# A change to a kernel

A Trainium2 kernel in Tile for eight cores. Each change is traced through the code before it is run; then its result is given, and at the end why.

## The inputs

From the reference program:

~~~python
kernel_name = 'mk_vit_tower_d1_tok_img1024_r4_2ecd1b'
~~~

The reference program's inputs, by name, type and shape, before any split over the cores:

~~~text
x: bfloat16 [32, 96, 96, 3]
L0_tok_W_proj: bfloat16 [256, 768]
L0_tok_b_proj: bfloat16 [256]
L0_tok_pos_emb: bfloat16 [36, 256]
L0_attn_Wq: bfloat16 [256, 256]
L0_attn_Wk: bfloat16 [256, 256]
L0_attn_Wv: bfloat16 [256, 256]
L0_attn_Wo: bfloat16 [256, 256]
L0_ffn_gate_w: bfloat16 [8, 256]
L0_ffn_w1: bfloat16 [8, 256, 704]
L0_ffn_w2: bfloat16 [8, 704, 256]
L0_ffn_w3: bfloat16 [8, 256, 704]
L0_ffn_sw1: bfloat16 [256, 384]
L0_ffn_sw2: bfloat16 [384, 256]
L0_ffn_sw3: bfloat16 [256, 384]
~~~

## The kernel

This version passes the check below. Lines that stand in the diff are not repeated here, as marked.

~~~python
import numpy as np
import ml_dtypes
import concourse.bass as bass
import concourse.tile as tile
from concourse import mybir
from concourse.kernels.custom_comms.mesh import tile_mesh_allgather_device
ACT = mybir.ActivationFunctionType
ALU = mybir.AluOpType
AX = mybir.AxisListType
# ... lines 10 to 33 stand in the diff
    n = p % 64
    blk("MASK")[:, 0:36] = (n[:, None] <= np.arange(36)[None, :]) & (n[:, None] < 36)
    k = np.arange(72)
    blk("TRI")[:72] = (k[:, None] < k[None, :]) - 256.0 * np.eye(72)
    blk("ONE")[:72] = 1.0
    blk("IOTA")[:] = np.repeat(np.arange(64), 4)[None, :] - 256.0
    blk("PAR")[:, 0] = np.where((p // 16) % 2 == 0, 0.25, 0.0)
    blk("PAR")[:, 1] = np.where((p // 16) % 2 == 1, 0.25, 0.0)
    for i in range(2):
# ... lines 43 to 78 stand in the diff
        gn = sp.tile([8, 256], BF, name="gn")
        P.dma_start(out=gn[:], in_=ins["L0_ffn_gate_w"][:, :])
        sw1 = wp.tile([128, 2, 384], BF, name="sw1")
        sw3 = wp.tile([128, 2, 384], BF, name="sw3")
        sw2 = wp.tile([128, 3, 256], BF, name="sw2")
# ... lines 84 to 89 stand in the diff
            b = wp.tile([128, 2, 768], BF, name=f"w3_{e}")
            c = wp.tile([128, 6, 256], BF, name=f"w2_{e}")
            P.memset(a[:, :, 704:768], 0.0)
            P.memset(b[:, :, 704:768], 0.0)
            P.memset(c[64:128, 5, :], 0.0)
            nc.sync.dma_start(out=a[:, :, 0:704], in_=ins["L0_ffn_w1"][e].rearrange("(t p) k -> p t k", p=128))
            nc.sync.dma_start(out=b[:, :, 0:704], in_=ins["L0_ffn_w3"][e].rearrange("(t p) k -> p t k", p=128))
            nc.sync.dma_start(out=c[:, 0:5, :], in_=ins["L0_ffn_w2"][e, 0:640].rearrange("(t p) k -> p t k", p=128))
            nc.sync.dma_start(out=c[0:64, 5, :], in_=ins["L0_ffn_w2"][e, 640:704])
            w1.append(a); w3.append(b); w2.append(c)
        def K(n, rows=slice(0, 128), cols=None):
            lo, hi = C[n]
# ... lines 102 to 132 stand in the diff
            t = ps()
# ... lines 134 to 197 stand in the diff
        dg = sp.tile([128, 2, 72], F32, name="dg")
        V.tensor_scalar(out=ve[:], in0=sm[:, 0:2], scalar1=1e-5, scalar2=None, op0=ALU.add)
# ... lines 200 to 261 stand in the diff
                        im = g * 2 + i
# ... lines 263 to 310 stand in the diff
                T.matmul(lg[0:72, g * 8:(g + 1) * 8], lhsT=h2b[:, k, g * 72:(g + 1) * 72], rhs=gT[:, k, :], start=(k == 0), stop=(k == 1), skip_group_check=True)
# ... lines 312 to 324 stand in the diff
        T.matmul(pq[0:72, 8:16], lhsT=tri, rhs=mk[:, 1, :], start=True, stop=False, skip_group_check=True)
# ... lines 326 to 414 stand in the diff
            a = ps()
            b = ps()
            for w, t in ((w1[e], a), (w3[e], b)):
                for j in range(6):
                    for k in range(2):
                        T.matmul(t[:, j * 64:(j + 1) * 64], lhsT=w[:, k, j * 128:(j + 1) * 128], rhs=xg[:, e // 4, k, e % 4, :], start=(k == 0), stop=(k == 1))
            sg = rp.tile([128, 432], BF, tag="sil", name="sg")
            gg = rp.tile([128, 432], BF, tag="gg", name="gg")
# ... lines 423 to 428 stand in the diff
                for i in range(2):
                    T.matmul(y[i * 64:(i + 1) * 64, 0:256], lhsT=gl[2 * pr + i][:, j * 64:(j + 1) * 64], rhs=w2[2 * pr + i][:, j, :], start=(j == 0), stop=(j == 5), skip_group_check=True)
            S.activation(out=ysb[:, pr, :], in_=y[:, 0:256], func=ACT.Copy, scale=ws[:, pr:pr + 1])
# ... lines 432 to 442 stand in the diff
        nc.sync.dma_start(out=of[:, 0:8, :], in_=ev[:, 0:8, :])
        nc.scalar.dma_start(out=of[:, 8:16, :], in_=ev[:, 8:16, :])
~~~

## The check

Each version is built for the chip and then run in the instruction-level simulator with its race detector on. The run must end, and the outputs must be finite and agree with the reference within bounds. A version can fail by a data race, a semaphore race, a deadlock, NaN or inf, wrong values, a read of memory that it has not written, or a refusal by the build. The simulator fills memory that was never written with NaN and refuses most reads of bytes that still belong to an earlier tile. Tile gives a tile its slot at its first write; tiles of one tag take their slots in the order in which the code first writes them, while other ready work may be reordered; a deadlock over slots is found when the kernel is built.

## Change 1, to the kernel above

~~~diff
--- before.py
+++ after.py
@@ -10,24 +10,21 @@
 BF = mybir.dt.bfloat16
 F32 = mybir.dt.float32
 ALL = ("core_a", "core_b", "hbm")
-_W = dict(ID=128, CC0=256, CC1=256, SEL=144, MASK=64, TRI=72, ONE=72, IOTA=256, PAR=2, SELP=72, C256=1, PAD=1)
-C = {}
+_WA = dict(ID=128)
+_WB = dict(SEL=144, MASK=64, TRI=72, ONE=72, IOTA=256, PAR=2, SELP=72, C256=1, PAD=1)
+C = {"ID": (0, 128)}
 _o = 0
-for _k, _v in _W.items():
+for _k, _v in _WB.items():
     C[_k] = (_o, _o + _v)
     _o += _v
-C_END = _o
+CB_END = _o
 def input_shard_spec():
     return {"x": (ALL, None, None, None)}
 def _consts():
-    c = np.zeros((128, C_END), np.float32)
+    c = np.zeros((128, CB_END), np.float32)
     def blk(n):
         return c[:, C[n][0]:C[n][1]]
     p = np.arange(128)
-    blk("ID")[:] = np.eye(128)
-    cc = np.eye(256) - 1.0 / 256
-    blk("CC0")[:] = cc[:128]
-    blk("CC1")[:] = cc[128:]
     for n in range(36):
         blk("SEL")[n] = (np.arange(144) % 36 == n)
     blk("SEL")[36] = 1.0
@@ -43,36 +40,45 @@
         for n in range(36):
             blk("SELP")[i * 64 + n, i * 36 + n] = 1.0
     blk("C256")[:] = 1.0 / 256
-    return c.astype(ml_dtypes.bfloat16)
+    return np.eye(128).astype(ml_dtypes.bfloat16), c.astype(ml_dtypes.bfloat16)
 def kernel(tc, ins, outs):
     nc = tc.nc
     V, S, P, T = nc.vector, nc.scalar, nc.gpsimd, nc.tensor
     out = outs[0]
-    cdram = nc.inline_tensor(_consts(), name="kconsts")
+    ca, cb_ = _consts()
+    cdA = nc.inline_tensor(ca, name="kconsta")
+    cdB = nc.inline_tensor(cb_, name="kconstb")
     with (
         tc.sbuf_pool(name="wts", bufs=1) as wp,
         tc.sbuf_pool(name="act", bufs=1) as sp,
         tc.sbuf_pool(name="rot", bufs=3) as rp,
         tc.psum_pool(name="hps", bufs=1) as hp,
-        tc.psum_pool(name="ps", bufs=6) as pp,
+        tc.psum_pool(name="ps", bufs=5) as pp,
     ):
         def ps(dt=F32):
             return pp.tile([128, 512 if dt == F32 else 1024], dt, tag="ps", name="ps")
         zer = sp.tile([128, 512], BF, name="zer")
         V.memset(zer[:], 0.0)
+        cst = {}
         wpn = sp.tile([128, 2, 768], BF, name="wpn")
         nc.sync.dma_start(out=wpn[:], in_=ins["L0_tok_W_proj"].rearrange("(t p) k -> p t k", p=128))
-        cst = sp.tile([128, C_END], BF, name="cst")
-        nc.scalar.dma_start(out=cst[:], in_=cdram[:, :])
+        idt = sp.tile([128, 128], BF, name="idt")
+        nc.scalar.dma_start(out=idt[:], in_=cdA[:, :])
         xt = sp.tile([72, 2, 768], BF, name="xt")
         xr = ins["x"].rearrange("b (h p) (w q) c -> w (b h) p (q c)", p=16, q=16)
         for w in (0, 3, 1, 4, 2, 5):
             (nc.sync if w < 3 else P).dma_start(
                 out=xt[(w % 3) * 24:(w % 3) * 24 + 24, w // 3, :].rearrange("a (p q) -> a p q", p=16), in_=xr[w])
         wn = {}
-        for n in "qkvo":
+        for n in "kqvo":
             wn[n] = sp.tile([128, 2, 256], BF, name=f"wn{n}")
-            nc.scalar.dma_start(out=wn[n][:], in_=ins[f"L0_attn_W{n}"].rearrange("(t p) k -> p t k", p=128))
+        cst = sp.tile([128, CB_END], BF, name="cst")
+        ld = lambda n: nc.sync.dma_start(out=wn[n][:], in_=ins[f"L0_attn_W{n}"].rearrange("(t p) k -> p t k", p=128))
+        ld("k")
+        ld("q")
+        ld("v")
+        nc.sync.dma_start(out=cst[:], in_=cdB[:, :])
+        ld("o")
         pos = sp.tile([37, 256], BF, name="pos")
         P.dma_start(out=pos[0:36, :], in_=ins["L0_tok_pos_emb"][:, :])
         P.dma_start(out=pos[36:37, :], in_=ins["L0_tok_b_proj"].rearrange("(a d) -> a d", a=1))
@@ -84,6 +90,18 @@
         nc.sync.dma_start(out=sw1[:], in_=ins["L0_ffn_sw1"].rearrange("(t p) k -> p t k", p=128))
         nc.sync.dma_start(out=sw3[:], in_=ins["L0_ffn_sw3"].rearrange("(t p) k -> p t k", p=128))
         nc.sync.dma_start(out=sw2[:], in_=ins["L0_ffn_sw2"].rearrange("(t p) k -> p t k", p=128))
+        hcb = sp.tile([128, 2, 172], BF, name="hcb")
+        sq1 = sp.tile([128, 2, 172], BF, name="sq1")
+        kT = sp.tile([128, 2, 172], BF, name="kT")
+        aa = sp.tile([128, 4, 8, 64], BF, name="aa")
+        va = sp.tile([128, 2, 16, 17], BF, name="va")
+        onesf = sp.tile([128, 128], F32, name="onesf")
+        orow = sp.tile([1, 256], BF, name="orow")
+        P.memset(aa[:, :, :, 36:64], 0.0)
+        P.memset(va[:, :, :, 16:17], 1.0)
+        P.memset(orow[:], 1.0)
+        mhalf = sp.tile([128, 2], F32, name="mhalf")
+        P.memset(mhalf[:], -0.5)
         w1, w3, w2 = [], [], []
         for e in range(8):
             a = wp.tile([128, 2, 768], BF, name=f"w1_{e}")
@@ -102,31 +120,31 @@
             if cols is not None:
                 lo, hi = lo + cols[0], lo + cols[1]
             return cst[rows, lo:hi]
-        ident = K("ID")
+        ident = idt[:, :]
         eps = sp.tile([128, 1], F32, name="eps")
         V.memset(eps[:], 1.0)
         dmy = sp.tile([128, 1], F32, name="dmy")
         S.activation(out=dmy[:], in_=eps[:], func=ACT.Sqrt)
-        onesf = sp.tile([128, 128], F32, name="onesf")
         V.memset(onesf[:], 1.0)
-        hcb = sp.tile([128, 2, 172], BF, name="hcb")
-        sq1 = sp.tile([128, 2, 172], BF, name="sq1")
-        kT = sp.tile([128, 2, 172], BF, name="kT")
-        aa = sp.tile([128, 4, 8, 64], BF, name="aa")
-        va = sp.tile([128, 2, 16, 17], BF, name="va")
         for t in (hcb, sq1, kT):
             V.memset(t[:, :, 144:172], 0.0)
-        V.memset(aa[:, :, :, 36:64], 0.0)
-        V.memset(va[:, :, :, 16:17], 1.0)
-        hT = hp.tile([128, 512], F32, name="hT")
+        hT = [hp.tile([128, 512], F32, name=f"hT{d}") for d in range(2)]
         hN = hp.tile([72, 2, 256], F32, name="hN")
-        T.matmul(hT[:, :], lhsT=zer[:, 0:128], rhs=zer[:, :], start=True, stop=False, skip_group_check=True)
+        mrow = hT[1][0:1, 144:288]
+        T.matmul(hT[0][:, :], lhsT=zer[:, 0:128], rhs=zer[:, :], start=True, stop=False, skip_group_check=True)
+        T.matmul(hT[1][:, :], lhsT=zer[:, 0:128], rhs=zer[:, :], start=True, stop=False, skip_group_check=True)
         T.matmul(hN[:].rearrange("p a b -> p (a b)"), lhsT=zer[:, 0:72], rhs=zer[:, :], start=True, stop=False, skip_group_check=True)
         wm = ps()
         for _ in range(6):
-            T.matmul(wm[:, :], lhsT=zer[:, 0:128], rhs=zer[:, :], start=True, stop=True)
+            T.matmul(wm[:, 0:256], lhsT=zer[:, 0:128], rhs=zer[:, 0:256], start=True, stop=True)
         def acc(o, lhsT, rhs):
             T.matmul(o, lhsT=lhsT, rhs=rhs, start=False, stop=False, skip_group_check=True)
+        cc = sp.tile([128, 2, 256], BF, name="cc")
+        c256 = sp.tile([128, 1], BF, name="c256")
+        V.memset(c256[:], 1.0 / 256)
+        V.memset(cc[:], -1.0 / 256)
+        for e in range(2):
+            V.tensor_scalar(out=cc[:, e, e * 128:(e + 1) * 128], in0=ident, scalar1=-1.0 / 256, scalar2=None, op0=ALU.add)
         wpT = sp.tile([128, 6, 256], BF, name="wpT")
         wpm = sp.tile([128, 8], BF, name="wpm")
         for kk in range(3):
@@ -134,64 +152,62 @@
             for j in range(2):
                 k = kk * 2 + j
                 for e in range(2):
-                    T.matmul(t[:, j * 256:(j + 1) * 256], lhsT=wpn[:, e, k * 128:(k + 1) * 128], rhs=K(f"CC{e}"), start=(e == 0), stop=(e == 1))
+                    T.matmul(t[:, j * 256:(j + 1) * 256], lhsT=wpn[:, e, k * 128:(k + 1) * 128], rhs=cc[:, e, :], start=(e == 0), stop=(e == 1))
             o = wpT[:, kk * 2:kk * 2 + 2, :].rearrange("p a b -> p (a b)")
             if kk == 1:
                 V.tensor_copy(out=o, in_=t[:, :])
             else:
                 S.copy(out=o, in_=t[:, :])
         xT = sp.tile([128, 6, 144], BF, name="xT")
-        t = ps(BF)
-        for g in range(2):
-            for k in range(6):
-                T.transpose(t[:, k * 144 + g * 72:k * 144 + g * 72 + 72], xt[:, g, k * 128:(k + 1) * 128], ident[0:72, 0:72])
         for hf in range(2):
+            t = ps(BF)
+            for g in range(2):
+                for j in range(3):
+                    T.transpose(t[:, j * 144 + g * 72:j * 144 + g * 72 + 72], xt[:, g, (hf * 3 + j) * 128:(hf * 3 + j + 1) * 128], ident[0:72, 0:72])
             o = xT[:, hf * 3:hf * 3 + 3, :].rearrange("p k (a w) -> p k a w", w=6)
-            i = t[:, hf * 432:(hf + 1) * 432].rearrange("p (k w a) -> p k a w", k=3, w=6)
+            i = t[:, 0:432].rearrange("p (k w a) -> p k a w", k=3, w=6)
             if hf == 0:
                 V.tensor_copy(out=o, in_=i)
             else:
                 S.copy(out=o, in_=i)
+        wT = {}
+        for i, n in enumerate("kqv"):
+            wT[n] = sp.tile([128, 2, 256], BF, name=f"wT{n}")
+            t = ps(BF)
+            for k in range(2):
+                for e in range(2):
+                    T.transpose(t[:, k * 256 + e * 128: k * 256 + e * 128 + 128], wn[n][:, e, k * 128:(k + 1) * 128], ident)
+            o = wT[n][:].rearrange("p a b -> p (a b)")
+            if i == 1:
+                S.copy(out=o, in_=t[:, 0:512])
+            else:
+                V.tensor_copy(out=o, in_=t[:, 0:512])
+        for k in range(6):
+            for d in range(2):
+                acc(hT[d][:, 0:144], wpT[:, k, d * 128:(d + 1) * 128], xT[:, k, :])
         psf = sp.tile([37, 1], F32, name="psf")
         posc = sp.tile([37, 256], BF, name="posc")
         posm = sp.tile([37, 1], BF, name="posm")
         V.tensor_reduce(out=psf[:], in_=pos[:], axis=AX.X, op=ALU.add)
         V.tensor_scalar(out=psf[:], in0=psf[:], scalar1=1.0 / 256, scalar2=None, op0=ALU.mult)
         V.tensor_scalar(out=posc[:], in0=pos[:], scalar1=psf[:, 0:1], scalar2=None, op0=ALU.subtract)
-        V.tensor_copy(out=posm[:], in_=psf[:])
         for d in range(2):
-            for k in range(6):
-                acc(hT[:, d * 144:(d + 1) * 144], wpT[:, k, d * 128:(d + 1) * 128], xT[:, k, :])
-            acc(hT[:, d * 144:(d + 1) * 144], posc[:, d * 128:(d + 1) * 128], K("SEL", slice(0, 37)))
-        wT = {}
-        for i, n in enumerate("qkv"):
-            wT[n] = sp.tile([128, 2, 256], BF, name=f"wT{n}")
-            t = ps(BF)
-            for k in range(2):
-                for e in range(2):
-                    T.transpose(t[:, k * 256 + e * 128: k * 256 + e * 128 + 128], wn[n][:, e, k * 128:(k + 1) * 128], ident)
-            o = wT[n][:].rearrange("p a b -> p (a b)")
-            if i == 0:
-                S.copy(out=o, in_=t[:, 0:512])
-            else:
-                V.tensor_copy(out=o, in_=t[:, 0:512])
-        hTv = hT[:, 0:288].rearrange("p (a b) -> p a b", a=2)
-        V.tensor_copy(out=hcb[:, :, 0:144], in_=hTv)
-        S.activation(out=sq1[:, :, 0:144], in_=hTv, func=ACT.Square)
-        tk, tq, tv = ps(), ps(), ps()
+            acc(hT[d][:, 0:144], posc[:, d * 128:(d + 1) * 128], K("SEL", slice(0, 37)))
+        S.copy(out=hcb[:, 0, 0:144], in_=hT[0][:, 0:144])
+        V.tensor_copy(out=hcb[:, 1, 0:144], in_=hT[1][:, 0:144])
+        S.activation(out=sq1[:, 0, 0:144], in_=hcb[:, 0, 0:144], func=ACT.Square)
+        V.tensor_tensor(out=sq1[:, 1, 0:144], in0=hcb[:, 1, 0:144], in1=hcb[:, 1, 0:144], op=ALU.mult)
+        tk, tq = ps(), ps()
         for tt, n in ((tk, "k"), (tq, "q")):
             for d in range(2):
                 for k in range(2):
                     T.matmul(tt[:, d * 144:(d + 1) * 144], lhsT=wT[n][:, k, d * 128:(d + 1) * 128], rhs=hcb[:, k, 0:144], start=(k == 0), stop=(k == 1))
-        sm = ps()
-        for g in range(2):
-            for i in range(2):
-                for k in range(2):
-                    T.matmul(sm[i * 64:(i + 1) * 64, g:g + 1], lhsT=sq1[:, k, (g * 2 + i) * 36:(g * 2 + i) * 36 + 64], rhs=K("C256"), start=(k == 0), stop=(k == 1), skip_group_check=True)
-        for g in range(2):
-            for k in range(2):
-                for i in range(2):
-                    T.matmul(tv[i * 64:(i + 1) * 64, g * 256:(g + 1) * 256], lhsT=hcb[:, k, (g * 2 + i) * 36:(g * 2 + i) * 36 + 64], rhs=wT["v"][:, k, :], start=(k == 0), stop=(k == 1), skip_group_check=True)
+            if n == "k":
+                sm = ps()
+                for g in range(2):
+                    for k in range(2):
+                        for i in range(2):
+                            T.matmul(sm[i * 64:(i + 1) * 64, g:g + 1], lhsT=sq1[:, k, (g * 2 + i) * 36:(g * 2 + i) * 36 + 64], rhs=c256[:], start=(k == 0), stop=(k == 1), skip_group_check=True)
         ve = sp.tile([128, 2], F32, name="ve")
         rc = sp.tile([128, 2], F32, name="rc")
         rn = sp.tile([128, 2], F32, name="rn")
@@ -200,62 +216,40 @@
         V.reciprocal(out=rc[:], in_=ve[:])
         for g in range(2):
             V.tensor_scalar(out=dg[:, g, :], in0=K("SELP"), scalar1=rc[:, g:g + 1], scalar2=None, op0=ALU.mult)
+        qr = sp.tile([128, 2, 2, 144], BF, name="qr")
+        qT = sp.tile([128, 2, 2, 144], BF, name="qT")
+        kr = sp.tile([128, 2, 144], BF, name="kr")
+        parf = sp.tile([128, 2], F32, name="parf")
+        P.tensor_copy(out=parf[:], in_=K("PAR"))
+        tqv = tq[:, 0:288].rearrange("p (a b) -> p a b", a=2)
+        S.copy(out=kr[:].rearrange("p a b -> p (a b)"), in_=tk[:, 0:288])
+        S.activation(out=qr[:, :, 0, :], in_=tqv, func=ACT.Copy, scale=parf[:, 0:1])
         bc = ps()
         for g in range(2):
             T.matmul(bc[:, g * 72:(g + 1) * 72], lhsT=onesf[:], rhs=dg[:, g, :], start=True, stop=True)
+        tv = ps()
+        for g in range(2):
+            for k in range(2):
+                for i in range(2):
+                    T.matmul(tv[i * 64:(i + 1) * 64, g * 256:(g + 1) * 256], lhsT=hcb[:, k, (g * 2 + i) * 36:(g * 2 + i) * 36 + 64], rhs=wT["v"][:, k, :], start=(k == 0), stop=(k == 1), skip_group_check=True)
+        V.tensor_scalar(out=qr[:, :, 1, :], in0=tqv, scalar1=parf[:, 1:2], scalar2=None, op0=ALU.mult)
         rb = sp.tile([128, 144], BF, name="rb")
         S.activation(out=rb[:], in_=bc[:, 0:144], func=ACT.Sqrt)
         S.activation(out=rn[:], in_=rc[:], func=ACT.Sqrt)
-        parf = sp.tile([128, 2], F32, name="parf")
-        V.tensor_copy(out=parf[:], in_=K("PAR"))
-        qr = sp.tile([128, 2, 2, 144], BF, name="qr")
-        qT = sp.tile([128, 2, 2, 144], BF, name="qT")
-        kr = sp.tile([128, 2, 144], BF, name="kr")
-        tqv = tq[:, 0:288].rearrange("p (a b) -> p a b", a=2)
-        S.copy(out=kr[:].rearrange("p a b -> p (a b)"), in_=tk[:, 0:288])
-        S.activation(out=qr[:, :, 0, :], in_=tqv, func=ACT.Copy, scale=parf[:, 0:1])
-        V.tensor_scalar(out=qr[:, :, 1, :], in0=tqv, scalar1=parf[:, 1:2], scalar2=None, op0=ALU.mult)
         V.tensor_tensor(out=kT[:, :, 0:144], in0=kr[:], in1=rb[:].unsqueeze(1).broadcast_to([128, 2, 144]), op=ALU.mult)
         V.tensor_tensor(out=qT[:].rearrange("p a b c -> p (a b) c"), in0=qr[:].rearrange("p a b c -> p (a b) c"),
                         in1=rb[:].unsqueeze(1).broadcast_to([128, 4, 144]), op=ALU.mult)
-        for g in range(2):
-            o = va[:, g, :, 0:16]
-            i = tv[:, g * 256:(g + 1) * 256].rearrange("p (h d) -> p h d", h=16)
-            if g == 0:
-                S.activation(out=o, in_=i, func=ACT.Copy, scale=rn[:, 0:1])
-            else:
-                V.tensor_scalar(out=o, in0=i, scalar1=rn[:, 1:2], scalar2=None, op0=ALU.mult)
-        t = ps()
-        for k in range(6):
-            for e in range(2):
-                T.matmul(t[:, k:k + 1], lhsT=wpn[:, e, k * 128:(k + 1) * 128], rhs=K("C256"), start=(e == 0), stop=(e == 1), skip_group_check=True)
-        t2 = t
-        V.tensor_copy(out=wpm[:, 0:6], in_=t2[:, 0:6])
-        for g in range(2):
+        def hn_x(g):
             for k in range(6):
                 acc(hN[:, g, :], xT[:, k, g * 72:(g + 1) * 72], wpT[:, k, :])
-                acc(hT[0:72, 288 + g:289 + g], xT[:, k, g * 72:(g + 1) * 72], wpm[:, k:k + 1])
             acc(hN[:, g, :], K("SEL", slice(0, 37), (0, 72)), posc[:, :])
-            acc(hT[0:72, 288 + g:289 + g], K("SEL", slice(0, 37), (0, 72)), posm[:, :])
-        woT = sp.tile([128, 2, 256], BF, name="woT")
-        t = ps()
-        for k in range(2):
-            for e in range(2):
-                T.matmul(t[:, k * 256:(k + 1) * 256], lhsT=wn["o"][:, e, k * 128:(k + 1) * 128], rhs=K(f"CC{e}"), start=(e == 0), stop=(e == 1))
-        V.tensor_copy(out=woT[:].rearrange("p a b -> p (a b)"), in_=t[:, :])
-        gT = sp.tile([128, 2, 8], BF, name="gT")
-        t = ps()
-        tb = ps(BF)
-        for k in range(2):
-            T.transpose(tb[:, k * 8:k * 8 + 8], gn[:, k * 128:(k + 1) * 128], ident[0:8, 0:8])
-            for e in range(2):
-                T.matmul(t[:, 64 + k:65 + k], lhsT=wn["o"][:, e, k * 128:(k + 1) * 128], rhs=K("C256"), start=(e == 0), stop=(e == 1), skip_group_check=True)
-        V.tensor_copy(out=gT[:].rearrange("p a b -> p (a b)"), in_=tb[:, 0:16])
-        V.tensor_copy(out=wpm[:, 6:8], in_=t[:, 64:66])
+        hn_x(0)
         sqa = sp.tile([128, 4, 288], BF, name="sqa")
         mk36 = K("MASK", cols=(0, 36)).unsqueeze(1).broadcast_to([128, 8, 36])
+        st = []
         for rg in range(4):
             t = ps()
+            st.append(t)
             for g in range(2):
                 for d in range(2):
                     for i in range(2):
@@ -263,48 +257,73 @@
                         T.matmul(t[i * 64:(i + 1) * 64, (g * 2 + d) * 72:(g * 2 + d + 1) * 72].rearrange("p (a b) -> p a b", a=2),
                                  lhsT=kT[rg * 32:(rg + 1) * 32, d, im * 36:im * 36 + 64],
                                  rhs=qT[rg * 32:(rg + 1) * 32, d, :, im * 36:im * 36 + 36], start=True, stop=True, skip_group_check=True)
-            if rg == 1:
-                V.scalar_tensor_tensor(out=sqa[:, rg, :].rearrange("p (a q) -> p a q", a=8), in0=t[:, 0:288].rearrange("p (a q) -> p a q", a=8),
+        for rg in (0, 3, 1, 2):
+            t = st[rg]
+            v = sqa[:, rg, :].rearrange("p (a q) -> p a q", a=8)
+            if rg == 3:
+                V.scalar_tensor_tensor(out=v, in0=t[:, 0:288].rearrange("p (a q) -> p a q", a=8),
                                        scalar=1.0, in1=mk36, op0=ALU.add, op1=ALU.mult)
-                v = sqa[:, rg, :].rearrange("p (a q) -> p a q", a=8)
                 V.tensor_tensor(out=aa[:, rg, :, 0:36], in0=v, in1=v, op=ALU.mult)
             else:
                 S.activation(out=sqa[:, rg, :], in_=t[:, 0:288], func=ACT.Square, bias=1.0)
-                V.tensor_tensor(out=aa[:, rg, :, 0:36], in0=sqa[:, rg, :].rearrange("p (a q) -> p a q", a=8), in1=mk36, op=ALU.mult)
+                V.tensor_tensor(out=aa[:, rg, :, 0:36], in0=v, in1=mk36, op=ALU.mult)
+            if rg == 0:
+                S.activation(out=va[:, 0, :, 0:16], in_=tv[:, 0:256].rearrange("p (h d) -> p h d", h=16), func=ACT.Copy, scale=rn[:, 0:1])
+                V.tensor_scalar(out=va[:, 1, :, 0:16], in0=tv[:, 256:512].rearrange("p (h d) -> p h d", h=16), scalar1=rn[:, 1:2], scalar2=None, op0=ALU.mult)
+        S.activation(out=dmy[:], in_=sqa[:, 2, 0:1], func=ACT.Silu)
         yv = sp.tile([128, 2, 256], BF, name="yv")
         zz = sp.tile([128, 2, 16], F32, name="zz")
         zr = sp.tile([128, 2, 16], F32, name="zr")
         yT = sp.tile([128, 2, 144], BF, name="yT")
-        ty = ps(BF)
+        ov = []
         for g in range(2):
             o = ps()
-            ov = o[:, 0:272].rearrange("p (h d) -> p h d", h=16)
+            ov.append(o[:, 0:272].rearrange("p (h d) -> p h d", h=16))
             for i in range(2):
                 r = slice(i * 64, (i + 1) * 64)
                 T.matmul(o[r, 0:272], lhsT=K("MASK", r), rhs=va[r, g, :, :].rearrange("p h d -> p (h d)"), start=True, stop=False, skip_group_check=True)
-            for hd in range(16):
-                for i in range(2):
-                    r = slice(i * 64, (i + 1) * 64)
-                    d, rg, par = hd // 8, (hd % 8) // 2, hd % 2
-                    T.matmul(ov[r, hd, :], lhsT=aa[r, rg, g * 4 + d * 2 + par, :], rhs=va[r, g, hd, :],
-                             start=False, stop=True, skip_group_check=True)
-            V.tensor_scalar(out=zz[:, g, :], in0=ov[:, :, 16], scalar1=2e-6, scalar2=None, op0=ALU.add)
+            for rg in (0, 3, 1, 2):
+                for d in range(2):
+                    for par in range(2):
+                        for i in range(2):
+                            r = slice(i * 64, (i + 1) * 64)
+                            hd = d * 8 + rg * 2 + par
+                            T.matmul(ov[g][r, hd, :], lhsT=aa[r, rg, g * 4 + d * 2 + par, :], rhs=va[r, g, hd, :],
+                                     start=False, stop=True, skip_group_check=True)
+        for g in range(2):
+            V.tensor_scalar(out=zz[:, g, :], in0=ov[g][:, :, 16], scalar1=2e-6, scalar2=None, op0=ALU.add)
             V.reciprocal(out=zr[:, g, :], in_=zz[:, g, :])
-            V.tensor_tensor(out=yv[:, g, :].rearrange("p (h d) -> p h d", h=16), in0=ov[:, :, 0:16],
+            V.tensor_tensor(out=yv[:, g, :].rearrange("p (h d) -> p h d", h=16), in0=ov[g][:, :, 0:16],
                             in1=zr[:, g, :].unsqueeze(2).broadcast_to([128, 16, 16]), op=ALU.mult)
+        woT = sp.tile([128, 2, 256], BF, name="woT")
+        t = ps()
+        for k in range(2):
+            for e in range(2):
+                T.matmul(t[:, k * 256:(k + 1) * 256], lhsT=wn["o"][:, e, k * 128:(k + 1) * 128], rhs=cc[:, e, :], start=(e == 0), stop=(e == 1))
+        S.copy(out=woT[:].rearrange("p a b -> p (a b)"), in_=t[:, :])
+        gT = sp.tile([128, 2, 8], BF, name="gT")
+        tb = ps(BF)
+        for k in range(2):
+            T.transpose(tb[:, k * 8:k * 8 + 8], gn[:, k * 128:(k + 1) * 128], ident[0:8, 0:8])
+        S.copy(out=gT[:].rearrange("p a b -> p (a b)"), in_=tb[:, 0:16])
+        hn_x(1)
+        ty = ps(BF)
+        for g in range(2):
             for k in range(2):
                 T.transpose(ty[:, k * 256 + g * 128:k * 256 + g * 128 + 128], yv[:, g, k * 128:(k + 1) * 128], ident)
         S.copy(out=yT[:].rearrange("p k (a b) -> p k a b", a=4), in_=ty[:, 0:512].rearrange("p (k a b) -> p k a b", k=2, a=4)[:, :, :, 0:36])
         for d in range(2):
             for k in range(2):
-                acc(hT[:, d * 144:(d + 1) * 144], woT[:, k, d * 128:(d + 1) * 128], yT[:, k, :])
+                acc(hT[d][:, 0:144], woT[:, k, d * 128:(d + 1) * 128], yT[:, k, :])
+        for g in range(2):
+            for k in range(2):
+                acc(hN[:, g, :], yT[:, k, g * 72:(g + 1) * 72], woT[:, k, :])
         h2b = sp.tile([128, 2, 144], BF, name="h2b")
         sq2 = sp.tile([128, 2, 144], BF, name="sq2")
-        V.tensor_copy(out=h2b[:], in_=hTv)
-        S.activation(out=sq2[:], in_=hTv, func=ACT.Square)
-        for g in range(2):
-            for k in range(2):
-                acc(hN[:, g, :], yT[:, k, g * 72:(g + 1) * 72], woT[:, k, :])
+        S.copy(out=h2b[:, 0, :], in_=hT[0][:, 0:144])
+        V.tensor_copy(out=h2b[:, 1, :], in_=hT[1][:, 0:144])
+        S.activation(out=sq2[:, 0, :], in_=h2b[:, 0, :], func=ACT.Square)
+        V.tensor_tensor(out=sq2[:, 1, :], in0=h2b[:, 1, :], in1=h2b[:, 1, :], op=ALU.mult)
         lg = ps()
         for g in range(2):
             for k in range(2):
@@ -312,13 +331,19 @@
         v2 = ps()
         for g in range(2):
             for k in range(2):
-                T.matmul(v2[0:72, g:g + 1], lhsT=sq2[:, k, g * 72:(g + 1) * 72], rhs=K("C256"), start=(k == 0), stop=(k == 1), skip_group_check=True)
+                T.matmul(v2[0:72, g:g + 1], lhsT=sq2[:, k, g * 72:(g + 1) * 72], rhs=c256[:], start=(k == 0), stop=(k == 1), skip_group_check=True)
+        v2e = sp.tile([72, 2], F32, name="v2e")
+        rs2 = sp.tile([72, 2], F32, name="rs2")
+        rsh = sp.tile([72, 2], F32, name="rsh")
         m8 = sp.tile([72, 2, 8], F32, name="m8")
         mk = sp.tile([72, 2, 8], BF, name="mk")
         lgv = lg[0:72, 0:16].rearrange("p (a b) -> p a b", a=2)
         for g in range(2):
             V.max(out=m8[:, g, :], in_=lgv[:, g, :])
         V.tensor_tensor(out=mk[:], in0=lgv, in1=m8[:, :, 1:2].broadcast_to([72, 2, 8]), op=ALU.is_ge)
+        V.tensor_scalar(out=v2e[:], in0=v2[0:72, 0:2], scalar1=1e-5, scalar2=None, op0=ALU.add)
+        P.tensor_tensor(out=rs2[:], in0=v2e[:], in1=mhalf[0:72, :], op=ALU.pow)
+        P.tensor_scalar(out=rsh[:], in0=rs2[:], scalar1=0.5, scalar2=None, op0=ALU.mult)
         pq = ps()
         tri, one = K("TRI", slice(0, 72)), K("ONE", slice(0, 72))
         T.matmul(pq[0:72, 0:8], lhsT=tri, rhs=mk[:, 0, :], start=True, stop=True, skip_group_check=True)
@@ -326,89 +351,46 @@
         T.matmul(pq[0:72, 8:16], lhsT=one, rhs=mk[:, 0, :], start=False, stop=True, skip_group_check=True)
         pm = sp.tile([72, 2, 8], BF, name="pm")
         V.tensor_copy(out=pm[:].rearrange("p a b -> p (a b)"), in_=pq[0:72, 0:16])
-        v2e = sp.tile([72, 2], F32, name="v2e")
-        rc2 = sp.tile([72, 2], F32, name="rc2")
-        rs2 = sp.tile([72, 2], F32, name="rs2")
-        rsh = sp.tile([72, 2], F32, name="rsh")
-        V.tensor_scalar(out=v2e[:], in0=v2[0:72, 0:2], scalar1=1e-5, scalar2=None, op0=ALU.add)
-        V.reciprocal(out=rc2[:], in_=v2e[:])
-        S.activation(out=rs2[:], in_=rc2[:], func=ACT.Sqrt)
-        S.activation(out=rsh[:], in_=rc2[:], func=ACT.Sqrt, scale=0.25)
-        S.activation(out=dmy[:], in_=rsh[0:1, 0:1].broadcast_to([1, 1]) if False else eps[:], func=ACT.Silu)
+        lgs = sp.tile([72, 2, 8], F32, name="lgs")
+        V.tensor_tensor(out=lgs[:], in0=lgv, in1=m8[:, :, 0:1].broadcast_to([72, 2, 8]), op=ALU.subtract)
         x2 = sp.tile([72, 2, 256], BF, name="x2")
-        S.activation(out=x2[:, 0, :], in_=hN[:, 0, :], func=ACT.Copy, scale=rs2[:, 0:1])
-        V.tensor_scalar(out=x2[:, 1, :], in0=hN[:, 1, :], scalar1=rs2[:, 1:2], scalar2=None, op0=ALU.mult)
+        for g in range(2):
+            S.activation(out=x2[:, g, :], in_=hN[:, g, :], func=ACT.Copy, scale=rs2[:, g:g + 1])
         oh = sp.tile([72, 2, 2, 64, 4], BF, name="oh")
         io = K("IOTA", slice(0, 72)).rearrange("p (s e) -> p s e", e=4)
-        xg = sp.tile([128, 2, 2, 4, 64], BF, name="xg")
         for hf in range(2):
             for g in range(2):
                 V.tensor_tensor(out=oh[:, hf, g, :, :], in0=pm[:, g, hf * 4:hf * 4 + 4].unsqueeze(1).broadcast_to([72, 64, 4]),
                                 in1=io, op=ALU.is_equal)
-            t = ps()
+        x2T = sp.tile([128, 2, 144], BF, name="x2T")
+        t = ps(BF)
+        for g in range(2):
+            for k in range(2):
+                T.transpose(t[:, k * 144 + g * 72:k * 144 + g * 72 + 72], x2[:, g, k * 128:(k + 1) * 128], ident[0:72, 0:72])
+        S.copy(out=x2T[:].rearrange("p a b -> p (a b)"), in_=t[:, 0:288])
+        xg = sp.tile([128, 2, 2, 4, 64], BF, name="xg")
+        def gather(hf):
             for d in range(2):
+                t = ps()
                 for g in range(2):
-                    T.matmul(t[:, d * 256:(d + 1) * 256], lhsT=x2[:, g, d * 128:(d + 1) * 128], rhs=oh[:, hf, g, :, :].rearrange("p s e -> p (s e)"), start=(g == 0), stop=(g == 1))
-            for d in range(2):
-                i = t[:, d * 256:(d + 1) * 256].rearrange("p (s e) -> p e s", e=4)
+                    T.matmul(t[:, 0:256], lhsT=x2[:, g, d * 128:(d + 1) * 128], rhs=oh[:, hf, g, :, :].rearrange("p s e -> p (s e)"), start=(g == 0), stop=(g == 1))
+                i = t[:, 0:256].rearrange("p (s e) -> p e s", e=4)
                 if d == 0:
                     S.copy(out=xg[:, hf, d, :, :], in_=i)
                 else:
                     V.tensor_copy(out=xg[:, hf, d, :, :], in_=i)
-        x2T = sp.tile([128, 2, 144], BF, name="x2T")
-        t = ps(BF)
-        for g in range(2):
-            for k in range(2):
-                T.transpose(t[:, k * 144 + g * 72:k * 144 + g * 72 + 72], x2[:, g, k * 128:(k + 1) * 128], ident[0:72, 0:72])
-        S.copy(out=x2T[:].rearrange("p a b -> p (a b)"), in_=t[:, 0:288])
-        lgs = sp.tile([72, 2, 8], F32, name="lgs")
-        ex = sp.tile([72, 2, 8], F32, name="ex")
-        th = sp.tile([72, 2, 8], F32, name="th")
-        dn = sp.tile([72, 2, 8], F32, name="dn")
-        sme = sp.tile([72, 2], F32, name="sme")
-        rsm = sp.tile([72, 2], F32, name="rsm")
-        cb = sp.tile([72, 2, 8], BF, name="cb")
-        V.tensor_tensor(out=lgs[:], in0=lgv, in1=m8[:, :, 0:1].broadcast_to([72, 2, 8]), op=ALU.subtract)
-        for g in range(2):
-            S.activation(out=th[:, g, :], in_=lgs[:, g, :], func=ACT.Tanh, scale=rsh[:, g:g + 1])
-        V.tensor_scalar(out=dn[:], in0=th[:], scalar1=-1.0, scalar2=1.0, op0=ALU.mult, op1=ALU.add)
-        V.reciprocal(out=dn[:], in_=dn[:])
-        V.scalar_tensor_tensor(out=ex[:], in0=th[:], scalar=1.0, in1=dn[:], op0=ALU.add, op1=ALU.mult)
-        V.tensor_reduce(out=sme[:], in_=ex[:], axis=AX.X, op=ALU.add)
-        V.reciprocal(out=rsm[:], in_=sme[:])
-        V.tensor_tensor(out=cb[:], in0=ex[:], in1=rsm[:].unsqueeze(2).broadcast_to([72, 2, 8]), op=ALU.mult)
-        ohT = sp.tile([128, 4, 144], BF, name="ohT")
-        t = ps(BF)
-        for p_ in range(4):
-            for g in range(2):
-                for i in range(2):
-                    T.transpose(t[i * 64:(i + 1) * 64, p_ * 144 + g * 72:p_ * 144 + g * 72 + 72],
-                            oh[:, p_ // 2, g, :, (p_ % 2) * 2 + i], ident[0:72, 0:72])
-        V.tensor_copy(out=ohT[:].rearrange("p a b -> p (a b)"), in_=t[:, 0:576])
-        wsp = ps()
-        for e in range(8):
-            for g in range(2):
-                T.matmul(wsp[(e % 2) * 64:(e % 2) * 64 + 64, e // 2:e // 2 + 1], lhsT=oh[:, e // 4, g, :, e % 4], rhs=cb[:, g, e:e + 1], start=(g == 0), stop=(g == 1), skip_group_check=True)
-        ws = sp.tile([128, 4], F32, name="ws")
-        V.tensor_copy(out=ws[:], in_=wsp[:, 0:4])
-        for g in range(2):
-            for k in range(2):
-                acc(hT[0:72, 288 + g:289 + g], yT[:, k, g * 72:(g + 1) * 72], wpm[:, 6 + k:7 + k])
-        mean = sp.tile([72, 2], F32, name="mean")
-        V.tensor_copy(out=mean[:], in_=hT[0:72, 288:290])
-        a = ps()
-        b = ps()
-        for w, t in ((sw1, a), (sw3, b)):
+        gather(0)
+        sa = ps()
+        sb = ps()
+        for w, t in ((sw1, sa), (sw3, sb)):
             for j in range(3):
                 for k in range(2):
                     T.matmul(t[:, j * 144:(j + 1) * 144], lhsT=w[:, k, j * 128:(j + 1) * 128], rhs=x2T[:, k, :], start=(k == 0), stop=(k == 1))
-        sg = rp.tile([128, 432], BF, tag="sil", name="sg")
-        gg = rp.tile([128, 432], BF, tag="gg", name="gg")
-        S.activation(out=sg[:], in_=a[:, 0:432], func=ACT.Silu)
-        V.tensor_tensor(out=gg[:], in0=sg[:], in1=b[:, 0:432], op=ALU.mult)
-        for g in range(2):
-            for j in range(3):
-                acc(hN[:, g, :], gg[:, j * 144 + g * 72:j * 144 + g * 72 + 72], sw2[:, j, :])
+        ssg = rp.tile([128, 432], BF, tag="sil", name="sg")
+        sgg = rp.tile([128, 432], BF, tag="gg", name="gg")
+        S.activation(out=ssg[:], in_=sa[:, 0:432], func=ACT.Silu)
+        V.tensor_tensor(out=sgg[:], in0=ssg[:], in1=sb[:, 0:432], op=ALU.mult)
+        gather(1)
         ysb = sp.tile([128, 4, 256], BF, name="ysb")
         gl = {}
         def ab(e):
@@ -423,6 +405,7 @@
             S.activation(out=sg[:, 0:384], in_=a[:, 0:384], func=ACT.Silu)
             V.tensor_tensor(out=gg[:, 0:384], in0=sg[:, 0:384], in1=b[:, 0:384], op=ALU.mult)
             gl[e] = gg
+        ws = sp.tile([128, 4], F32, name="ws")
         def yy(pr):
             y = ps()
             for j in range(6):
@@ -432,11 +415,60 @@
         def comb(pr):
             for g in range(2):
                 acc(hN[:, g, :], ohT[:, pr, g * 72:(g + 1) * 72], ysb[:, pr, :])
-        ab(0); ab(1); ab(2); yy(0); ab(3); comb(0); ab(4); yy(1); ab(5); comb(1); ab(6); yy(2); ab(7); comb(2); yy(3); comb(3)
+        ab(0)
+        for g in range(2):
+            for j in range(3):
+                acc(hN[:, g, :], sgg[:, j * 144 + g * 72:j * 144 + g * 72 + 72], sw2[:, j, :])
+        ex = sp.tile([72, 2, 8], F32, name="ex")
+        th = sp.tile([72, 2, 8], F32, name="th")
+        dn = sp.tile([72, 2, 8], F32, name="dn")
+        sme = sp.tile([72, 2], F32, name="sme")
+        rsm = sp.tile([72, 2], F32, name="rsm")
+        cb = sp.tile([72, 2, 8], BF, name="cb")
+        for g in range(2):
+            S.activation(out=th[:, g, :], in_=lgs[:, g, :], func=ACT.Tanh, scale=rsh[:, g:g + 1])
+        V.tensor_scalar(out=dn[:], in0=th[:], scalar1=-1.0, scalar2=1.0, op0=ALU.mult, op1=ALU.add)
+        V.reciprocal(out=dn[:], in_=dn[:])
+        V.scalar_tensor_tensor(out=ex[:], in0=th[:], scalar=1.0, in1=dn[:], op0=ALU.add, op1=ALU.mult)
+        V.tensor_reduce(out=sme[:], in_=ex[:], axis=AX.X, op=ALU.add)
+        V.reciprocal(out=rsm[:], in_=sme[:])
+        V.tensor_tensor(out=cb[:], in0=ex[:], in1=rsm[:].unsqueeze(2).broadcast_to([72, 2, 8]), op=ALU.mult)
+        ab(1)
+        ohT = sp.tile([128, 4, 144], BF, name="ohT")
+        t = ps(BF)
+        for p_ in range(4):
+            for g in range(2):
+                for i in range(2):
+                    T.transpose(t[i * 64:(i + 1) * 64, p_ * 144 + g * 72:p_ * 144 + g * 72 + 72],
+                                oh[:, p_ // 2, g, :, (p_ % 2) * 2 + i], ident[0:72, 0:72])
+        V.tensor_copy(out=ohT[:].rearrange("p a b -> p (a b)"), in_=t[:, 0:576])
+        wsp = ps()
+        for e in range(8):
+            for g in range(2):
+                T.matmul(wsp[(e % 2) * 64:(e % 2) * 64 + 64, e // 2:e // 2 + 1], lhsT=oh[:, e // 4, g, :, e % 4], rhs=cb[:, g, e:e + 1], start=(g == 0), stop=(g == 1), skip_group_check=True)
+        V.tensor_copy(out=ws[:], in_=wsp[:, 0:4])
+        t = ps()
+        for k in range(8):
+            for e in range(2):
+                src = wpn[:, e, k * 128:(k + 1) * 128] if k < 6 else wn["o"][:, e, (k - 6) * 128:(k - 5) * 128]
+                T.matmul(t[:, k:k + 1], lhsT=src, rhs=c256[:], start=(e == 0), stop=(e == 1), skip_group_check=True)
+        V.tensor_copy(out=wpm[:], in_=t[:, 0:8])
+        V.tensor_copy(out=posm[:], in_=psf[:])
+        for k in range(6):
+            acc(mrow, wpm[:, k:k + 1], xT[:, k, :])
+        for k in range(2):
+            acc(mrow, wpm[:, 6 + k:7 + k], yT[:, k, :])
+        acc(mrow, posm[:, :], K("SEL", slice(0, 37)))
+        mr = sp.tile([1, 144], BF, name="mr")
+        V.tensor_copy(out=mr[:], in_=mrow)
+        ab(2)
+        yy(0)
+        for g in range(2):
+            acc(hN[:, g, :], mr[:, g * 72:(g + 1) * 72], orow[:, :])
+        ab(3); comb(0); yy(1); ab(4); ab(5); comb(1); yy(2); ab(6); ab(7); comb(2); yy(3); comb(3)
         mine = sp.tile([72, 512], BF, name="mine")
         every = sp.tile([72, 8, 512], BF, name="every")
-        S.activation(out=mine[:, 0:256], in_=hN[:, 0, :], func=ACT.Identity, bias=mean[:, 0:1])
-        V.tensor_scalar(out=mine[:, 256:512], in0=hN[:, 1, :], scalar1=mean[:, 1:2], scalar2=None, op0=ALU.add)
+        S.copy(out=mine[:], in_=hN[:].rearrange("p a b -> p (a b)"))
         tile_mesh_allgather_device(tc, every[:], mine[:], "R p f -> S p R f", replica_groups=[list(range(8))])
         of = out.rearrange("b n d -> (b n) d").rearrange("(r p) d -> p r d", p=72)
         ev = every[:].rearrange("p r (g d) -> p (r g) d", g=2)
~~~

### Trace

1. Hunks in order.
- Constants split: `_WB` keeps SEL onwards, ID becomes `kconsta`, CC0/CC1 go.
- Pools: `ps` drops to 5 slots; `hT` becomes two tiles. `wn` loads and `cst` move to sync.
- Memsets of `aa`, `va`, `orow`, `mhalf` go to GpSimd.
- `mrow` aliases `hT[1][0:1, 144:288]`; `cc` and `c256` are built on chip.
- xT, wT, hT, sm and tv are reordered; `parf` moves to GpSimd.
- Scores keep four tiles in `st`; two `o` tiles are filled before either is read.
- woT and gT move later; LayerNorm 2 uses GpSimd `pow`.
- Gather becomes one PSUM tile per d; shared-expert accumulation and router weights move between `ab` calls.
- The mean becomes a row added by a rank-1 matmul; `mine` becomes one copy.

2. Constants. `C = {"ID": (0, 128)}` would overlay SEL if `K("ID")` were still called, but `ident = idt[:, :]` replaces it and no `blk("ID")` remains. `K("CC…")` is gone from woT and wpT, and the C256 uses became `c256`. `cc` starts as -1/256. For e=0 columns 0..127 become eye-1/256; for e=1 columns 128..255. That is rows e*128+p of the old matrix. 255/256 fits bf16's 8 significant bits, so the values are equal. The first `K` call comes after `cst` is rebound from `{}` to the tile and its DMA written.

3. PSUM space. `hT0`, `hT1` and `hN` (2*256*4 = 2048 bytes) take three banks, `ps` takes five; the total is 8. A bf16 tile of 1024 is also 2048 bytes. It fits exactly.

4. Do five slots deadlock? At attention tk, tq, sm, bc and tv are five. sm is first written between the tk and tq matmuls, so it takes its slot before tq. st0 needs a release: tk is freed by `S.copy(out=kr…)`, tq by the two `qr` reads, sm by `ve`, bc by `rb`. None waits on an st tile. tv stays live with st0..st3: five. The first `o` then needs tv or a score tile. tv is read at `if rg == 0`, needing only `rn`, and st0 is freed by its Square. No matmul into `o` is needed for those. Closed.

5. Later slots. Two `o`, woT's t, tb and ty make at most five, each with an independent reader. lg lives until `lgs`, v2 until `v2e`, pq until `pm`; then x2T's t, two gather tiles, sa and sb follow, and lg is already released by program text before x2T. In the expert phase `ab` takes a and b, `yy` takes y, all consumed at once.

6. The `gg` tag has three slots: sgg, gg0, gg1. gg2 needs sgg's readers, which stand after `ab(0)`, before `ab(2)`. gg3 needs gg0, read by `yy(0)` before `ab(3)`. gg4 needs gg1, same. gg5 needs gg2, read by `yy(1)`, printed before `ab(4)`. gg6 needs gg3, read too. gg7 needs gg4, read by `yy(2)`, before `ab(6)`. No cycle. `sil` tiles are consumed inside each call.

7. has_written of `mrow`. The Trainium skill's PSUM page says a first matmul clears the whole bank over the quadrants written, and a later one adds where bits are set. `T.matmul(hT[1][:, :], … start=True …)` writes zeros to all 512 columns and sets every bit. All later writes to that bank go through `acc` with start False. So columns 144..287 begin at zero, and no start reaches the bank again.

8. Mean content. wpm[:, k] for k<6 is the mean over output features of W_proj, for 6 and 7 of W_o through `wn["o"]`, (k-6)*128. The shapes: lhsT [128,1], rhs [128,144], out [1,144]. Bias: posm [37,1] with SEL [37,144], where row 36 is all ones. Then lhsT mr [1,72], rhs orow [1,256] adds the token mean to 256 columns. Token order in xT and yT is that of hN, so slices g*72 match. Is hN polluted before x2 reads it? The x2 activations come earlier in the program, so the later `acc` is a tracked write after read. mr is bf16: a relative error of about 2^-9 in a mean, under the bf16 output rounding's scale.

9. Does hN get all its terms? hn_x(0) precedes the scores, hn_x(1) precedes ty, and both g get the two yT terms before x2. posc is included. hT[d] gets six x terms, posc, then two y terms. Complete.

10. Accumulation groups. sm in order g, k, i: i=0 writes partitions 0..63, i=1 64..127, distinct quadrants, so a start in one leaves the other's bits alone; g=1 starts after g=0 closed. For `ov`, MASK matmuls start both halves over 272 columns, then all 32 head matmuls add with start False. hd = d*8+rg*2+par covers 0..15 once, matching rg=(hd%8)//2. Two row tiles share the bank, but at different column quadrants.

11. Masks and tails. rg 3 now takes the VectorE path: (s+1)*mask squared equals (s+1)^2*mask for a 0/1 mask. Each rg writes `aa[…, 0:36]`, GpSimd writes 36:64, and `va` column 16 is set to 1. hcb and sq1 cover 0..143 by data per d and 144..171 by memset, and the last slice is 108..172. No unwritten byte. `dmy` reads sqa[:, 2, 0:1], written by rg 2 just before.

12. Operand legality. GpSimd must not touch PSUM: `parf` copies from SBUF cst; `pow` reads v2e and mhalf, both SBUF fp32; rsh reads rs2. v2e is made by VectorE from PSUM. rs2 = (var+1e-5)^-0.5 is positive based, so no NaN; rsh = 0.5*rs2 equals the old sqrt of 0.25/var. Whether the build accepts `pow` in a GpSimd tensor_tensor the Trainium skill does not say; this is the residual doubt. VectorE's two-input ops with PSUM take only one PSUM input: lgv with m8, ov with zr, sb with ssg. The squares of hcb and h2b read SBUF on both sides from partition 0.

13. Precision of squares: bf16 copies are squared instead of fp32. Errors average over 256 terms. The h2b feeding the logits was bf16 before too, so routing is unchanged apart from ordering of fp32 sums.

14. Closures and order. `comb` reads ohT, bound before `comb(0)`; `yy` reads ws, written before `yy(0)`. `ws` needs cb, computed after `ab(0)`. oh for both halves is complete before `gather(0)`. The gathered t is [128,256] as (s e), rearranged to e s, the same as before. x2T is written before the shared matmuls. `mine` copies [72,512] from hN after all combs, with g order kept.

15. Weighing. No slot cycle, uninitialised read or wrong index appeared. The riskiest new access is `mrow` inside hT[1]'s bank, closed by the zero matmul over all 512 columns. What remains is the acceptance of `pow` and small rounding changes. The forecast is a pass.

Verdict before the run: it passes the check (chance of passing: 84 in 100).

### Result

The version passed the check.

## Why change 1 passed

A near version was refused by the build:

~~~text
AssertionError: tensor_scalar on nc.gpsimd: op0=pow and op1=bypass must each be one of bypass, add, subtract, mult, max, min, is_equal, is_gt, is_ge, is_le, is_lt, the Pool engine's TENSOR_SCALAR op set (neuron-cc: NCC_IXCG966 "Instruction engine check failed (Pool)"; a bit-vector op pair is a Vector-engine-only form there, NCC_IBIR766). not_equal and the bit-vector ops run on nc.vector.tensor_scalar; divide, pow, mod and abs_max on neither engine's tensor_scalar
~~~

From that version to this one:

~~~diff
--- before.py
+++ after.py
@@ -101,4 +101,6 @@
         P.memset(va[:, :, :, 16:17], 1.0)
         P.memset(orow[:], 1.0)
+        mhalf = sp.tile([128, 2], F32, name="mhalf")
+        P.memset(mhalf[:], -0.5)
         w1, w3, w2 = [], [], []
         for e in range(8):
@@ -341,5 +343,5 @@
         V.tensor_tensor(out=mk[:], in0=lgv, in1=m8[:, :, 1:2].broadcast_to([72, 2, 8]), op=ALU.is_ge)
         V.tensor_scalar(out=v2e[:], in0=v2[0:72, 0:2], scalar1=1e-5, scalar2=None, op0=ALU.add)
-        P.tensor_scalar(out=rs2[:], in0=v2e[:], scalar1=-0.5, scalar2=None, op0=ALU.pow)
+        P.tensor_tensor(out=rs2[:], in0=v2e[:], in1=mhalf[0:72, :], op=ALU.pow)
         P.tensor_scalar(out=rsh[:], in0=rs2[:], scalar1=0.5, scalar2=None, op0=ALU.mult)
         pq = ps()
~~~

The place most easily broken is the inverse root of the variance on GpSimd. The near version wrote `P.tensor_scalar(out=rs2[:], in0=v2e[:], scalar1=-0.5, scalar2=None, op0=ALU.pow)`. Its build stopped with an assertion that the Pool engine's TENSOR_SCALAR set has no `pow`; the rule comes from the message, not from a skill page.

The passing version puts the exponent in a tile: `P.memset(mhalf[:], -0.5)` and `P.tensor_tensor(out=rs2[:], in0=v2e[:], in1=mhalf[0:72, :], op=ALU.pow)`. The pass shows that the builder takes `pow` in this form. Both inputs are SBUF fp32 of shape [72, 2]; VectorE has already brought `v2` out of PSUM into `v2e`, so GpSimd touches no PSUM. The next line, `P.tensor_scalar(out=rsh[:], … op0=ALU.mult)`, uses an op that the message lists.

The new row `mrow` in the bank of `hT[1]` holds too. The opening matmul with `start=True` covers all 512 columns with zeros, and every later write there goes through `acc` with `start=False`, so each adds. The slot order also holds with `bufs=5`: beside `hT[0]`, `hT[1]` and `hN` that makes 8 banks.

On a chip. No chip run of this version is shown, and a pass in the simulator leaves that open.

The trace in hindsight. Step 12 decided it: it singled out `pow` in the GpSimd `tensor_tensor` as the open point. The result settles that the builder accepts it, and that the rounding in steps 8 and 13 stays within the check. Step 5 holds: the last reader of `lg` is the `lgs` line, which stands before x2T. Step 13 is false in "routing is unchanged apart from ordering of fp32 sums": `sq1` is now squared from the bf16 `hcb`, which changes the variance, then `rb` and `rn`, then `yT`, and through it `h2b` and the logits by small rounding differences. The pass shows that these differences stay within the bounds of the check. The conclusions of the other steps hold against the printed code. Step 12 rested on unknown builder behaviour.

To carry over. When arithmetic moves to GpSimd, check the op against the set allowed for that instruction form: here `pow` was refused in `tensor_scalar` and accepted in `tensor_tensor` with the exponent in an SBUF tile.
